# A change to a kernel

A Trainium2 kernel in Tile. Each change is traced through the code before it is run; then its result is given, and at the end why.

## The reference

~~~python
import numpy as np
import jax
import jax.numpy as jnp
def _softmax(x, axis=-1):
    return jax.nn.softmax(x, axis=axis)
def _gelu(x):
    return jax.nn.gelu(x, approximate=True)
def _silu(x):
    return jax.nn.silu(x)
def _sigmoid(x):
    return jax.nn.sigmoid(x)
def _layernorm(x, axis=-1, eps=1e-5):
    m = jnp.mean(x, axis=axis, keepdims=True)
    v = jnp.var(x, axis=axis, keepdims=True)
    return (x - m) / jnp.sqrt(v + eps)
def _scatter_add(tgt, idx, src, axis=0):
    return tgt.at[idx].add(src)
def _segment_sum(src, seg, n):
    return jax.ops.segment_sum(src, seg, n)
kernel_name = 'mk_conv_preact_d2_conv_nchw256_f8a961'
def setup_inputs(seed: int = 0):
    np.random.seed(seed)
    _w = jnp.asarray
    def _rec_inputs():
        import jax
        import jax.numpy as jnp
        _gk = jax.random.key(seed)
        x = -0.0002928 + 1 * jax.random.normal(jax.random.fold_in(_gk, 1), (4, 256, 64, 64), jnp.float32)
        return x
    x = _rec_inputs()
    def _L0_conv_setup():
        import jax, jax.numpy as jnp
        import numpy as np
        from jax import lax
        NUM_HEADS = 8
        HEAD_DIM = 32
        DIM = NUM_HEADS * HEAD_DIM
        SR = 2
        B, H, W = (4, 64, 64)
        key = jax.random.key(seed)
        ks = jax.random.split(key, 6)
        x = jax.random.normal(ks[0], (B, DIM, H, W), dtype=jnp.float32)
        Wq = jax.random.normal(ks[1], (DIM, DIM), dtype=jnp.float32) * (1.0 / np.sqrt(DIM))
        Wk = jax.random.normal(ks[2], (DIM, DIM, SR, SR), dtype=jnp.float32) * (1.0 / np.sqrt(DIM * SR * SR))
        Wv = jax.random.normal(ks[3], (DIM, DIM, SR, SR), dtype=jnp.float32) * (1.0 / np.sqrt(DIM * SR * SR))
        rel_h = jax.random.normal(ks[4], (1, NUM_HEADS, HEAD_DIM, 1, H // SR), dtype=jnp.float32)
        rel_w = jax.random.normal(ks[5], (1, NUM_HEADS, HEAD_DIM, W // SR, 1), dtype=jnp.float32)
        return {'x': x, 'Wq': Wq, 'Wk': Wk, 'Wv': Wv, 'rel_h': rel_h, 'rel_w': rel_w}
    _L0_conv_all = _L0_conv_setup()
    _L0_conv_in = {k: v for k, v in _L0_conv_all.items() if k in ('Wq', 'Wk', 'Wv', 'rel_h', 'rel_w', )}
    del _L0_conv_all
    def _L1_conv_setup():
        import jax, jax.numpy as jnp
        import numpy as np
        from jax import lax
        DIM = 256
        NUM_HEADS = 8
        AREA = 4
        HEAD_DIM = DIM // NUM_HEADS
        def _conv1x1(x, w, b):
            return jnp.einsum('bchw,oc->bohw', x, w) + b[None, :, None, None]
        def _dwconv7(x, w, b):
            y = lax.conv_general_dilated(x, w, window_strides=(1, 1), padding=[(3, 3), (3, 3)], dimension_numbers=('NCHW', 'OIHW', 'NCHW'), feature_group_count=x.shape[1])
            return y + b[None, :, None, None]
        key = jax.random.key(seed)
        ks = jax.random.split(key, 7)
        B, C, H, W = (4, DIM, 64, 64)
        x = jax.random.normal(ks[0], (B, C, H, W), dtype=jnp.float32)
        s = 0.02
        w_qkv = jax.random.normal(ks[1], (3 * C, C), dtype=jnp.float32) * s
        b_qkv = jnp.zeros((3 * C,), dtype=jnp.float32)
        w_pe = jax.random.normal(ks[2], (C, 1, 7, 7), dtype=jnp.float32) * s
        b_pe = jnp.zeros((C,), dtype=jnp.float32)
        w_proj = jax.random.normal(ks[3], (C, C), dtype=jnp.float32) * s
        b_proj = jnp.zeros((C,), dtype=jnp.float32)
        return {'x': x, 'w_qkv': w_qkv, 'b_qkv': b_qkv, 'w_pe': w_pe, 'b_pe': b_pe, 'w_proj': w_proj, 'b_proj': b_proj}
    _L1_conv_all = _L1_conv_setup()
    _L1_conv_in = {k: v for k, v in _L1_conv_all.items() if k in ('w_qkv', 'b_qkv', 'w_pe', 'b_pe', 'w_proj', 'b_proj', )}
    del _L1_conv_all
    return {
        "x": x,
        "L0_conv_Wq": _L0_conv_in["Wq"],
        "L0_conv_Wk": _L0_conv_in["Wk"],
        "L0_conv_Wv": _L0_conv_in["Wv"],
        "L0_conv_rel_h": _L0_conv_in["rel_h"],
        "L0_conv_rel_w": _L0_conv_in["rel_w"],
        "L1_conv_w_qkv": _L1_conv_in["w_qkv"],
        "L1_conv_b_qkv": _L1_conv_in["b_qkv"],
        "L1_conv_w_pe": _L1_conv_in["w_pe"],
        "L1_conv_b_pe": _L1_conv_in["b_pe"],
        "L1_conv_w_proj": _L1_conv_in["w_proj"],
        "L1_conv_b_proj": _L1_conv_in["b_proj"],
    }
def reference(x, L0_conv_Wq, L0_conv_Wk, L0_conv_Wv, L0_conv_rel_h, L0_conv_rel_w, L1_conv_w_qkv, L1_conv_b_qkv, L1_conv_w_pe, L1_conv_b_pe, L1_conv_w_proj, L1_conv_b_proj):
    import jax
    import jax.numpy as jnp
    def _L0_conv_ref(x, Wq, Wk, Wv, rel_h, rel_w):
        import jax, jax.numpy as jnp
        import numpy as np
        from jax import lax
        NUM_HEADS = 8
        HEAD_DIM = 32
        DIM = NUM_HEADS * HEAD_DIM
        SR = 2
        B, H, W = (4, 64, 64)
        b, c, h, w = x.shape
        nh, hd = (NUM_HEADS, HEAD_DIM)
        scale = hd ** (-0.5)
        dn = ('NCHW', 'OIHW', 'NCHW')
        q = jnp.einsum('oc,bchw->bohw', Wq, x).reshape(b, nh, hd, h * w)
        k = lax.conv_general_dilated(x, Wk, window_strides=(SR, SR), padding='VALID', dimension_numbers=dn).reshape(b, nh, hd, -1)
        v = lax.conv_general_dilated(x, Wv, window_strides=(SR, SR), padding='VALID', dimension_numbers=dn).reshape(b, nh, hd, -1)
        attn = jnp.einsum('bhdn,bhdm->bhnm', q, k)
        pos = (rel_h + rel_w).reshape(nh, hd, -1)
        attn = attn + jnp.einsum('bhdn,hdm->bhnm', q, pos)
        attn = jax.nn.softmax(attn * scale, axis=-1)
        out = jnp.einsum('bhdm,bhnm->bhdn', v, attn).reshape(b, c, h, w)
        return out
    def _L1_conv_ref(x, w_qkv, b_qkv, w_pe, b_pe, w_proj, b_proj):
        import jax, jax.numpy as jnp
        import numpy as np
        from jax import lax
        DIM = 256
        NUM_HEADS = 8
        AREA = 4
        HEAD_DIM = DIM // NUM_HEADS
        def _conv1x1(x, w, b):
            return jnp.einsum('bchw,oc->bohw', x, w) + b[None, :, None, None]
        def _dwconv7(x, w, b):
            y = lax.conv_general_dilated(x, w, window_strides=(1, 1), padding=[(3, 3), (3, 3)], dimension_numbers=('NCHW', 'OIHW', 'NCHW'), feature_group_count=x.shape[1])
            return y + b[None, :, None, None]
        B, C, H, W = x.shape
        N = H * W
        nh, hd, area = (NUM_HEADS, HEAD_DIM, AREA)
        Na = N // area
        Ba = B * area
        qkv = _conv1x1(x, w_qkv, b_qkv)
        qkv = qkv.reshape(B, 3 * C, N).transpose(0, 2, 1)
        qkv = qkv.reshape(Ba, Na, nh, 3, hd)
        q = qkv[:, :, :, 0, :]
        k = qkv[:, :, :, 1, :]
        v = qkv[:, :, :, 2, :]
        scale = jnp.asarray(hd, x.dtype) ** (-0.5)
        attn = jnp.einsum('bihd,bjhd->bhij', q, k) * scale
        attn = jax.nn.softmax(attn, axis=-1)
        out = jnp.einsum('bhij,bjhd->bihd', attn, v)
        out = out.reshape(B, N, C)
        v_full = v.reshape(B, N, C)
        out = out.reshape(B, H, W, C).transpose(0, 3, 1, 2)
        v_full = v_full.reshape(B, H, W, C).transpose(0, 3, 1, 2)
        out = out + _dwconv7(v_full, w_pe, b_pe)
        return _conv1x1(out, w_proj, b_proj)
    def _gn(v, G=32, eps=1e-5):
        B_, C_, H_, W_ = v.shape
        g = v.reshape(B_, G, C_ // G, H_, W_)
        m = jnp.mean(g, axis=(2, 3, 4), keepdims=True)
        s = jnp.var(g, axis=(2, 3, 4), keepdims=True)
        return ((g - m) / jnp.sqrt(s + eps)).reshape(v.shape)
    def _ln_c(v, eps=1e-6):
        m = jnp.mean(v, axis=1, keepdims=True)
        s = jnp.var(v, axis=1, keepdims=True)
        return (v - m) / jnp.sqrt(s + eps)
    def _ln_t(v, eps=1e-5):
        m = jnp.mean(v, axis=-1, keepdims=True)
        s = jnp.var(v, axis=-1, keepdims=True)
        return (v - m) / jnp.sqrt(s + eps)
    def _to_tokens(v):
        B_, C_, H_, W_ = v.shape
        return v.reshape(B_, C_, H_ * W_).transpose(0, 2, 1)
    def _from_tokens(t, like):
        B_, C_, H_, W_ = like.shape
        return t.transpose(0, 2, 1).reshape(B_, C_, H_, W_)
    x = x + _L0_conv_ref(_gn(x), L0_conv_Wq, L0_conv_Wk, L0_conv_Wv, L0_conv_rel_h, L0_conv_rel_w)
    x = x + _L1_conv_ref(_gn(x), L1_conv_w_qkv, L1_conv_b_qkv, L1_conv_w_pe, L1_conv_b_pe, L1_conv_w_proj, L1_conv_b_proj)
    return x
~~~

## The kernel

This version passes the check below. Parts that the changes do not touch are left out, as marked.

~~~python
from collections import deque
from contextlib import ExitStack
import concourse.bass as bass
import concourse.tile as tile
from concourse import mybir
from concourse.masks import make_identity
from concourse._compat import with_exitstack
FP = mybir.dt.float32
I32 = mybir.dt.int32
AF = mybir.ActivationFunctionType
ALU = mybir.AluOpType
AX = mybir.AxisListType
P = 128
B, C, HH, WW = 4, 256, 64, 64
N = HH * WW
CT = C // P
NH, HD = 8, 32
NAREA = 4
TA = N // NAREA
RA = HH // NAREA
MK = 1024
NKT = MK // P
CH = 512
NCH = N // CH
RC = CH // WW
HALO = 3
# ... lines 27 to 29 left out
NTAP = 49
EPS = 1e-5
SCALE = HD ** -0.5
# ... lines 33 to 35 left out
UNITS = 2 * NCH
@with_exitstack
def direct_path(
# ... lines 39 to 41 left out
    wq0: bass.AP,
    wk0: bass.AP,
    wv0: bass.AP,
    relh: bass.AP,
    relw: bass.AP,
    wqkv: bass.AP,
    bqkv: bass.AP,
    wpe: bass.AP,
    bpe: bass.AP,
    wproj: bass.AP,
    bproj: bass.AP,
    out: bass.AP,
    bad: bass.AP,
):
    nc = tc.nc
    V, S, G, T = nc.vector, nc.scalar, nc.gpsimd, nc.tensor
    const = ctx.enter_context(tc.tile_pool(name="const", bufs=1))
# ... lines 59 to 61 left out
    xv = x.rearrange("b (t p) n -> b p t n", p=P)
    ov = out.rearrange("b (t p) n -> b p t n", p=P)
    xmid = [[dram.tile([P, CT, CH], FP, name=f"xmid_{b}_{c}") for c in range(NCH)] for b in range(B)]
    vals = [[dram.tile([P, CT, CH], FP, name=f"vals_{b}_{c}") for c in range(NCH)] for b in range(B)]
    conv = [[dram.tile([P, CT, CH], FP, name=f"conv_{b}_{c}") for c in range(NCH)] for b in range(B)]
    def chunk_tile(name):
        return pool.tile([P, CT, CH], FP, tag="chunk", name=name, bufs=6)
    def load_chunk(b, c, name):
# ... lines 70 to 98 stand in the diff
    G.memset(gmat, 0.125)
    G.affine_select(
        out=gmat, in_=gmat, compare_op=ALU.is_ge, fill=0.0, base=0,
        pattern=[[-8, P // 8], [0, 8]], channel_multiplier=1,
    )
    G.affine_select(
# ... lines 105 to 107 left out
    gmat = gmat.rearrange("p g e -> p (g e)")
    neghalf = const.tile([P, CT], FP, name="neghalf")
    G.memset(neghalf, -0.5)
    ones = const.tile([P, HD], FP, name="ones")
    G.memset(ones, 1.0)
# ... lines 113 to 118 stand in the diff
    def at(g, j, f):
        g, j = g + int(j // NKT), int(j % NKT)
        plan.setdefault((g, j), []).append(f)
    side = deque()
    def advance():
        try:
            next(side[0])
        except StopIteration:
            side.popleft()
# ... lines 128 to 132 left out
    def stats_of(key):
        if key not in stats:
            stats[key] = pool.tile([P, CT, NCH, 6], FP, tag="st", name=f"st_{key[0]}{key[1]}", bufs=2)
        return stats[key]
    def plan_norm(key, g, j):
        name = f"{key[0]}{key[1]}"
        made = {}
        def aggregate():
            for tag, cols in (("mv", 2), ("gmean", 1), ("dev", 1), ("gvar", 1)):
                shape = [P, CT, cols] if cols > 1 else [P, CT]
                made[tag] = pool.tile(shape, FP, tag=tag, name=f"{tag}_{name}", bufs=2)
# ... lines 144 to 146 left out
        def means():
            mv, mean, dev = made["mv"], made["gmean"], made["dev"]
            ps = ps_pair(f"gm_{name}")[:, 0, :CT]
            T.matmul(ps, lhsT=gmat, rhs=mv[:, :, 0], start=True, stop=True)
            S.copy(mean, ps)
# ... lines 152 to 154 left out
        def variances():
            ps = ps_pair(f"gv_{name}")[:, 0, :CT]
            T.matmul(ps, lhsT=gmat, rhs=made["dev"], start=True, stop=True)
            S.activation(made["gvar"], ps, AF.Identity, bias=eps)
            norm = pool.tile([P, 2, CT], FP, tag="norm", name=f"norm_{name}", bufs=5)
            shift, rstd = norm[:, 0, :], norm[:, 1, :]
            G.tensor_tensor(rstd, made["gvar"], neghalf, ALU.pow)
            G.tensor_tensor(shift, made["gmean"], rstd, ALU.mult)
            G.tensor_scalar(shift, shift, -1.0, None, ALU.mult)
            norms[key] = shift, rstd
        at(g, j, aggregate)
        at(g, j + 1, means)
        at(g, j + 3, variances)
    def normalize(key, dst, src, t):
        shift, rstd = norms[key]
        S.activation(dst, src, AF.Identity, bias=shift[:, t : t + 1], scale=rstd[:, t : t + 1])
    qs, ks, vs, atts, dens, avs = {}, {}, {}, {}, {}, {}
    def k_tile(key):
        return pool.tile([P, 2, MK], FP, tag="k", name="k_" + "_".join(map(str, key)), bufs=2)
    def v_tile(key):
        return pool.tile([P, NKT, C], FP, tag="v", name="v_" + "_".join(map(str, key)), bufs=2)
    def scores(unit, j):
        q, k = unit[1](), unit[2]()
        p = [pool.tile([P, 2, CH], FP, tag="p", name="p", bufs=13) for _ in range(2)]
        pairs = [ps_pair("s"), ps_pair("s")]
        for h in range(4):
            rows = slice(HD * h, HD * h + HD)
            T.matmul(
                pairs[h // 2][:, h % 2, :], lhsT=k[rows, unit[0], j * P : (j + 1) * P], rhs=q[rows, :],
                start=True, stop=True,
            )
        for i in range(2):
            S.activation(p[i], pairs[i], AF.Exp, scale=SCALE)
        return p
    def weighted(unit, j, p, av):
        v = unit[3]()
        for h in range(4):
            T.matmul(
                av[HD * h : HD * h + HD, :], lhsT=v[:, j, unit[0] * P + HD * h : unit[0] * P + HD * h + HD],
                rhs=p[h // 2][:, h % 2, :], start=(j == 0), stop=(j == NKT - 1),
            )
    def divisors(g, p, q, first, last):
        if first:
            dens[g] = psum.tile([P, CH], FP, tag="den", name="den", bufs=1)
        for h in range(4):
            T.matmul(
                dens[g][HD * h : HD * h + HD, :], lhsT=ones,
                rhs=(p[0], q[1])[h // 2][:, h % 2, :], start=first, stop=last,
            )
    def divide(g, unit):
        den_sb = pool.tile([P, CH], FP, tag="den", name="den_sb", bufs=1)
# ... lines 206 to 211 stand in the diff
        def reciprocals():
            rb = made["rb"] = pool.tile([P, CH], FP, tag="rb", name="rb", bufs=1)
            recs = dram.tile([4, CH], FP, tag="recs", name=f"recs_{g}", bufs=4)
            V.reciprocal(few[:, 1, :], few[:, 0, :])
            V.tensor_reduce(sums[:, :, g], few, AX.X, ALU.add)
            nc.sync.dma_start(recs.rearrange("h (q n) -> (h q) n", n=CH // HD), few[:, 1, :])
            for h in range(4):
                nc.sync.dma_start(rb[HD * h : HD * h + HD, :], recs[h : h + 1, :].to_broadcast([HD, CH]))
        def multiply():
            V.tensor_mul(unit[4]()[:, unit[0], :], avs.pop(g), made["rb"])
        at(g + 1, 7, reciprocals)
        at(g + 2, 3, multiply)
    def att_of(key):
        if key not in atts:
            atts[key] = pool.tile([P, CT, CH], FP, tag="att", name="att_" + "_".join(map(str, key)), bufs=1)
        return atts[key]
    def plan_a(b, u, prep):
        key = ("A", b)
# ... lines 230 to 242 stand in the diff
            for half, part in enumerate(areas.pop(a)):
                pixels = part.rearrange("p t (i u j w) -> p t u w i j", u=2, w=2, j=32)
                for t in range(CT):
                    for i in range(2):
                        normalize(
# ... lines 248 to 250 left out
                        )
        def make_k(a):
            if a == 0:
                taps["k"] = k_tile(key)
            k, ps = taps["k"], ps_pair(f"k0ps_{b}_{a}")
# ... lines 256 to 262 stand in the diff
                    if n == 3 or n == 7 and qd == 0:
                        yield
            S.copy(k[:, :, a * 256 : (a + 1) * 256], ps[:, :, :256])
            if a == NAREA - 1:
                for qd in range(2):
                    rows = k[:, qd, :].rearrange("p (i j) -> p i j", j=32)
                    V.tensor_add(rows, rows, relh_sb[:, qd : qd + 1, :].to_broadcast([P, 32, 32]))
                    V.tensor_add(rows, rows, relw_sb[:, qd, :].unsqueeze(2).to_broadcast([P, 32, 32]))
                ks[key] = k
        def make_v(a):
            if a == 0:
                taps["v"] = v_tile(key)
            v, ps = taps["v"], ps_pair(f"v0ps_{b}_{a}")
# ... lines 276 to 282 stand in the diff
                    if n == 3 or n == 7 and m == 0:
                        yield
            S.copy(v[:, 2 * a : 2 * a + 2, :], ps[:, :, :C])
            if a == NAREA - 1:
                vs[key] = v
        for c in range(NCH):
            at(prep + c // 2, 4 * (c % 2), lambda c=c: look(c))
            at(prep + c // 2, 4 * (c % 2) + 3, lambda c=c: add_stats(c))
        plan_norm(key, prep + 4, 1)
        for a in range(NAREA):
            g = u - NAREA + a
            at(g - 1, 2, lambda a=a: load(a))
            at(g - 1, 5, lambda a=a: make_taps(a))
            at(g, 0, lambda a=a: make_k(a))
            at(g, 3, lambda a=a: make_v(a))
        xcs, hqs = {}, {}
        def fetch(c):
            hqs[c] = load_chunk(b, c, "hq")
        def norm_chunk(c):
            for t in range(CT):
                normalize(key, hqs[c][:, t, :], hqs[c][:, t, :], t)
        def make_q(c):
            hq = hqs.pop(c)
            q = pool.tile([P, 2, CH], FP, tag="q", name=f"q0_{b}_{c}", bufs=2)
# ... lines 307 to 313 stand in the diff
                if qd == 0:
                    yield
            S.copy(q, ps)
            qs["A", b, c] = q
        def load_residual(c):
            xcs[c] = load_chunk(b, c, "xc")
        def add_residual(c):
            V.tensor_add(xcs[c], xcs[c], atts["A", b, c])
        def store_chunk(c):
            xc = xcs.pop(c)
# ... lines 324 to 326 left out
        for c in range(NCH):
            g = u + 2 * c
            at(g - 2, 4, lambda c=c: fetch(c))
            at(g - 1, 1, lambda c=c: norm_chunk(c))
            at(g - 1, 4, lambda c=c: make_q(c))
            at(g + 2, 4, lambda c=c: load_residual(c))
            at(g + 3, 4, lambda c=c: add_residual(c))
            at(g + 3, 5, lambda c=c: store_chunk(c))
# ... lines 335 to 344 left out
    def plan_b(b, u):
        key = ("B", b)
        hs = {}
        def load(a):
            hs[a] = pool.tile([P, CT, TA], FP, tag="h", name=f"h1_{b}_{a}", bufs=3)
# ... lines 350 to 353 left out
                normalize(key, hs[a][:, t, :], hs[a][:, t, :], t)
        kvs = {}
        def make_k(a, qd):
            if qd == 0:
                kvs["k"] = k_tile(("B", b, a))
# ... lines 359 to 365 stand in the diff
                if half == 0:
                    yield
            S.activation(
                k[:, qd, :].rearrange("p (h n) -> p h n", h=2), ps, AF.Identity, bias=bqkv_sb[:, 1, qd : qd + 1]
            )
            if qd == 1:
                ks["B", b, a] = k
        def make_v(a, half):
            if half == 0:
                kvs["v"] = v_tile(("B", b, a))
            v, ps = kvs["v"], ps_pair(f"v1ps_{b}_{a}_{half}").rearrange("p k (m c) -> p (k m) c", m=2)
# ... lines 377 to 383 stand in the diff
                if m == 1:
                    yield
            S.copy(v[:, 4 * half : 4 * half + 4, :], ps)
            if half == 1:
                vs["B", b, a] = v
        def make_q(c):
            q = pool.tile([P, 2, CH], FP, tag="q", name=f"q1_{b}_{c}", bufs=2)
# ... lines 391 to 397 stand in the diff
                    )
                if qd == 0:
                    yield
            for qd in range(2):
                S.activation(q[:, qd, :], ps[:, qd, :], AF.Identity, bias=bqkv_sb[:, 0, qd : qd + 1])
            qs["B", b, c] = q
        for a in range(NAREA):
            g = u + 4 * a
            at(g - 6, 3, lambda a=a: load(a))
            at(g - 5, 2, lambda a=a: norm(a))
            for qd in range(2):
                at(g - 4, 1 + 4 * qd, lambda a=a, qd=qd: make_k(a, qd))
            for half in range(2):
                at(g - 2 - half, 1, lambda a=a, half=half: make_v(a, 1 - half))
        for c in range(NCH):
            at(u + 2 * c - 1, 4, lambda c=c: make_q(c))
        rest = {}
        def load_rest(c):
            cv = chunk_tile(f"cv_{b}_{c}")
            xm = chunk_tile(f"xm_{b}_{c}")
# ... lines 418 to 420 left out
        def add_conv(c):
            V.tensor_add(rest[c][0], rest[c][0], atts["B", b, c])
        def project(c):
            cv, xm = rest[c]
# ... lines 425 to 431 stand in the diff
                if to == 0:
                    yield
            for to in range(CT):
                S.activation(cv[:, to, :], ps[:, to, :], AF.Identity, bias=bproj_sb[:, to : to + 1])
            soon(1, lambda: finish(c))
        def finish(c):
            cv, xm = rest.pop(c)
            V.tensor_add(xm, xm, cv)
            nc.sync.dma_start(ov[b][:, :, c * CH : (c + 1) * CH], xm)
        for c in range(NCH):
            g = u + 2 * c
            at(g + 3, 2, lambda c=c: load_rest(c))
            at(g + 3, 4, lambda c=c: add_conv(c))
            at(g + 3, 6, lambda c=c: project(c))
# ... lines 446 to 455 left out
    def plan_values(b, c, start):
        made = {}
        def load():
            made["h"] = chunk_tile(f"hv_{b}_{c}")
            nc.sync.dma_start(made["h"], xmid[b][c])
        def norm():
            for t in range(CT):
                normalize(("B", b), made["h"][:, t, :], made["h"][:, t, :], t)
        def values():
            h = made.pop("h")
# ... lines 466 to 472 stand in the diff
                if t == 0:
                    yield
            for t in range(CT):
                S.activation(h[:, t, :], ps[:, t, :], AF.Identity, bias=bqkv_sb[:, 2, t : t + 1])
            nc.sync.dma_start(vals[b][c], h)
        when = int(start * NKT)
        at(0, when, load)
        at(0, when + 5, norm)
        at(0, when + 7, values)
    def plan_conv(b, half, t, start, pace):
# ... lines 483 to 485 left out
        def load():
            made["v"] = pool.tile([P, RH + HALO, WW], FP, tag="vin", name=f"vin_{b}_{half}_{t}", bufs=2)
# ... lines 488 to 493 left out
        def tap(dy, dx):
            y0, y1 = max(0, -dy - row), min(RH, HH - dy - row)
            x0, x1 = max(0, -dx), min(WW, WW - dx)
            up = row + dy - top
            src = made["v"][:, y0 + up : y1 + up, x0 + dx : x1 + dx]
            n = (dy + HALO) * 7 + dx + HALO
            w = wpe_sb[:, t, n : n + 1]
            if dy == 0 and dx == 0:
                made["acc"] = pool.tile([P, RH, WW], FP, tag="acc", name=f"acc_{b}_{half}_{t}", bufs=1)
                V.tensor_scalar(made["acc"], src, w, bpv_sb[:, t : t + 1], ALU.mult, ALU.add)
            else:
                dst = made["acc"][:, y0:y1, x0:x1]
                V.scalar_tensor_tensor(dst, src, w, dst, ALU.mult, ALU.add)
        def store():
# ... lines 508 to 510 left out
                    made["acc"][:, c * RC : (c + 1) * RC, :].rearrange("p r w -> p (r w)"),
                )
        when = lambda units: int((start + units) * NKT)
        at(0, when(-0.6), load)
        taps = [(0, 0)] + [
# ... lines 516 to 523 stand in the diff
        u = i * UNITS
        if layer == "A":
            units += plan_a(b, u, u - UNITS)
            ends[b] = u + UNITS
            plan_norm(("B", b), u + UNITS + 1, 7)
        else:
            units += plan_b(b, u)
    begin, pace = 22.3, 6.3
    start = begin
    for b in range(B):
        assert start >= ends[b] + 6.0
        for c in range(NCH):
            plan_values(b, c, start - 3.7 + 0.4 * c if c < 5 else start + 3.0 * (c - 4))
        for half in range(2):
            for t in range(CT):
                plan_conv(b, half, t, start, pace)
                start += pace
    later, now = {}, [0]
    def soon(steps, f):
        later.setdefault(now[0] + steps, []).append(f)
    def do(g, j):
        for f in plan.pop((g, j), []):
            task = f()
            if task is not None:
                side.append(task)
    for g, j in sorted(k for k in plan if k[0] < 0):
        do(g, j)
        while side:
            advance()
    engines = mybir.EngineType
# ... lines 554 to 564 stand in the diff
            groups = [(9, 0, 0)]
        else:
            if j % 2:
                fold(j - 1, j)
            if j == 3:
                soon(3, lambda: fold(0, 2))
            if j % 3:
                add(1, j - j % 3, j)
            groups = [(9, 0, 0), (10, 4, 3), (11, 6, 6)]
        if j == NKT - 1:
# ... lines 575 to 577 left out
            soon(step - j, lambda: divide(g, units[g]))
    before = None
    last = len(units) * NKT
    while now[0] < last or plan or later or side:
        g, j = divmod(now[0], NKT)
        if now[0] < last:
            if j == 0:
# ... lines 585 to 591 stand in the diff
            weighted(*before)
            if j == 0:
                avs[g - 1] = pool.tile([P, CH], FP, tag="av", name="av_sb", bufs=2)
                S.copy(avs[g - 1], before[3])
        before = None
        if now[0] < last:
# ... lines 598 to 600 left out
            before = units[g], j, ps[j], av
        for f in later.pop(now[0], []):
            f()
        now[0] += 1
    within = pool.tile([P, 2 * len(units)], FP, tag="p", name="within", bufs=13)
    V.tensor_scalar(within, sums.rearrange("p k g -> p (k g)"), LIMIT, None, ALU.is_le)
    least = pool.tile([P, 1], FP, tag="least", name="least", bufs=1)
    V.tensor_reduce(least, within, AX.X, ALU.min)
    ps = ps_pair("count")[0:1, 0, 0:1]
    T.matmul(ps, lhsT=least, rhs=ones[:, 0:1], start=True, stop=True)
    V.tensor_scalar(bad, ps, -1.0, float(P), ALU.mult, ALU.add)
# ... lines 612 to 615 left out
def general_path(
# ... lines 617 to 619 left out
    wq0: bass.AP,
    wk0: bass.AP,
    wv0: bass.AP,
    relh: bass.AP,
    relw: bass.AP,
    wqkv: bass.AP,
    bqkv: bass.AP,
    wpe: bass.AP,
    bpe: bass.AP,
    wproj: bass.AP,
    bproj: bass.AP,
    out: bass.AP,
):
    nc = tc.nc
    V, S, G, T = nc.vector, nc.scalar, nc.gpsimd, nc.tensor
    const = ctx.enter_context(tc.tile_pool(name="gconst", bufs=1))
    pool = ctx.enter_context(tc.tile_pool(name="gwork", bufs=1))
    psum = ctx.enter_context(tc.tile_pool(name="gpsum", bufs=1, space=bass.MemoryType.PSUM))
    xv = x.rearrange("b (t p) n -> b p t n", p=P)
    ov = out.rearrange("b (t p) n -> b p t n", p=P)
    def load_x(b):
        tiles = []
        for a in range(NAREA):
            xt = pool.tile([P, CT, TA], FP, tag="x", name=f"x_{a}", bufs=5)
            nc.sync.dma_start(xt, xv[bass.ds(b, 1)].rearrange("o p t n -> p (o t) n")[:, :, a * TA : (a + 1) * TA])
            tiles.append(xt)
        return tiles
    wq0_sb = const.tile([P, CT, C], FP, name="wq0_sb")
    wk0_sb = const.tile([P, CT, 4, C], FP, name="wk0_sb")
    wv0_sb = const.tile([P, CT, 4, C], FP, name="wv0_sb")
    wqkv_sb = const.tile([P, CT, 3, C], FP, name="wqkv_sb")
    wp_sb = const.tile([P, CT, C], FP, name="wp_sb")
    S.dma_start(wk0_sb, wk0.rearrange("(t p) k o -> p t k o", p=P))
    S.dma_start(wv0_sb, wv0.rearrange("(t p) k o -> p t k o", p=P))
    S.dma_start(wq0_sb, wq0.rearrange("(t p) o -> p t o", p=P))
    relh_sb = const.tile([P, CT, 32], FP, name="relh_sb")
    relw_sb = const.tile([P, CT, 32], FP, name="relw_sb")
    S.dma_start(relh_sb, relh.rearrange("(t p) j -> p t j", p=P))
    S.dma_start(relw_sb, relw.rearrange("(t p) j -> p t j", p=P))
    G.dma_start(wqkv_sb, wqkv.rearrange("(t p) k o -> p t k o", p=P))
    G.dma_start(wp_sb, wproj.rearrange("(t p) o -> p t o", p=P))
    wpe_sb = const.tile([P, CT, 49], FP, name="wpe_sb")
    G.dma_start(wpe_sb, wpe.rearrange("(t p) k -> p t k", p=P))
    bqkv_sb = const.tile([P, 3, CT], FP, name="bqkv_sb")
    G.dma_start(bqkv_sb, bqkv.rearrange("k (t p) -> p k t", p=P))
    bpe_sb = const.tile([P, CT], FP, name="bpe_sb")
    G.dma_start(bpe_sb, bpe.rearrange("(t p) -> p t", p=P))
    bproj_sb = const.tile([P, CT], FP, name="bproj_sb")
    G.dma_start(bproj_sb, bproj.rearrange("(t p) -> p t", p=P))
    bv_row = const.tile([1, C], FP, name="bv_row")
    G.dma_start(bv_row, bqkv[2:3, :])
# ... lines 671 to 673 left out
    G.memset(gmat, 0.125)
    G.affine_select(
# ... lines 676 to 678 left out
    G.affine_select(
# ... lines 680 to 684 left out
    G.memset(neghalf, -0.5)
    ones_row = const.tile([1, P], FP, name="ones_row")
    G.memset(ones_row, 1.0)
# ... lines 688 to 695 left out
    T.matmul(bv_ps[:, :C], lhsT=ones_row, rhs=bv_row, start=True, stop=True)
# ... lines 697 to 702 left out
    def group_stats(st, name):
# ... lines 704 to 707 left out
        T.matmul(mean_ps[:, :CT], lhsT=gmat, rhs=mv[:, :, 0], start=True, stop=True)
# ... lines 709 to 715 left out
        T.matmul(var_ps[:, :CT], lhsT=gmat, rhs=dev, start=True, stop=True)
# ... lines 717 to 719 left out
        G.tensor_tensor(rstd, var, neghalf, ALU.pow)
# ... lines 721 to 734 left out
    def pair_tiles(tag, cols, bufs, name):
        return [pool.tile([P, cols], FP, tag=tag, name=f"{name}_{s}", bufs=bufs) for s in range(2)]
    def k_tiles(name):
        tiles = pair_tiles("k", MK, 6, name)
        for kt in tiles:
            G.memset(kt[32:33, :], 1.0)
            G.memset(kt[96:97, :], 1.0)
        return tiles
    def v_tile(name):
        v = pool.tile([P, NKT, NH // 2, 3, HD], FP, tag="v", name=name, bufs=2)
        for kt in range(NKT):
            G.memset(v[:, kt, :, 1, :], 1.0)
        return v
    def by_head_pairs(ap):
        return ap.rearrange("p (g e d) -> p g e d", e=2, d=HD)
    def spread_heads(tiles, cols, ps, bias):
        for i in range(4):
            dst = tiles[i % 2][64 * (i // 2) : 64 * (i // 2) + 32, cols]
            rows = slice(32 * i, 32 * i + 32)
            if bias is None:
                (S.copy if i < 2 else V.tensor_copy)(dst, ps[rows, :])
            elif i < 2:
                S.activation(dst, ps[rows, :], AF.Identity, bias=bias[rows, :])
            else:
                V.tensor_scalar_add(dst, ps[rows, :], bias[rows, :])
    def project_heads(tiles, cols, w, h, hcols, bias, name, wide=False):
        ps = ps_any(name, wide)
        for t in range(CT):
            T.matmul(ps, lhsT=w[:, t, :], rhs=h[:, t, hcols], start=(t == 0), stop=(t == CT - 1))
        spread_heads(tiles, cols, ps, bias)
    def max_item(u, n):
        qt, half = n // 2, n % 2
# ... lines 767 to 769 left out
        for i in range(2):
            T.matmul(
# ... lines 772 to 776 left out
        V.tensor_reduce(u.mx[:, qt, :, half], s, AX.X, ALU.max)
    def max_join(u):
        u.nm = pool.tile([P, 4, 2], FP, tag="nm", name="nm", bufs=2)
        V.tensor_reduce(u.nm, u.mx, AX.X, ALU.max, negate=True)
    def max_rows(u):
        ps = ps_small("nm_rows")
        for i in range(2):
            r = 32 + 64 * i
            for qt in range(4):
                T.matmul(
# ... lines 787 to 789 left out
            S.copy(u.q[r : r + 1, :], ps[r : r + 1, :])
    def probs(u, kt):
        s = ps_wide("s_exp")
        for i in range(2):
            rows = slice(64 * i, 64 * i + 33)
            T.matmul(
# ... lines 796 to 799 left out
        S.activation(p, s, AF.Exp, scale=SCALE)
        return p
    def weighted(u, av, kt, p):
        for i in range(2):
            T.matmul(
# ... lines 805 to 807 left out
    def divide(u, av):
        rc = pool.tile([P, CH], FP, tag="rc", name="rc", bufs=2)
        for i in range(2):
            o = slice(64 * i + 32 * u.s, 64 * i + 32 * u.s + 32)
            d = slice(64 * i + 32 - 32 * u.s, 64 * i + 64 - 32 * u.s)
            V.reciprocal(rc[o, :], av[d, :])
            row = 32 * (u.s + 2 * i)
            V.tensor_mul(u.att[row : row + 32, u.qd, :], av[o, :], rc[o, :])
    def attend(groups, side):
        units = [PairUnit(g, g % 2, s) for g in range(len(groups)) for s in range(2)]
# ... lines 818 to 820 left out
        open_unit(units[0])
        for n in range(8):
            max_item(units[0], n)
        max_join(units[0])
        max_rows(units[0])
        for ui, u in enumerate(units):
            nx = units[ui + 1] if ui + 1 < len(units) else None
            u.v, u.att = u.v_of(), u.att_of()
            av = psum.tile([P, CH], FP, tag="av", name="av", bufs=1)
            todo = side.get(ui, [])
# ... lines 831 to 854 left out
    def layer0(b, xs):
        st = stats_tile(f"st0")
        for a in range(NAREA):
            for half in range(2):
                add_stats(st, xs[a], a, half)
# ... lines 860 to 862 left out
        for a in range(NAREA):
            h = pool.tile([P, CT, RP * WW], FP, tag="h", name=f"h_0kv_{a}", bufs=2)
            taps = h[:, :, :TA].rearrange("p t (u w n) -> p t u w n", u=2, w=2)
            pixels = xs[a].rearrange("p t (i u j w) -> p t u w i j", u=2, w=2, j=32)
# ... lines 867 to 872 left out
            for qd in range(2):
                ps = ps_any(f"k0ps_{a}_{qd}", True)[:, :256]
                for n in range(8):
                    t, u, w = n // 4, n // 2 % 2, n % 2
                    T.matmul(
                        ps, lhsT=wk0_sb[:, t, 2 * u + w, qd * P : (qd + 1) * P],
# ... lines 879 to 882 left out
                V.tensor_add(kp, ps.rearrange("p (i j) -> p i j", j=32), relh_sb[:, qd : qd + 1, :].to_broadcast([P, 8, 32]))
                for i in range(4):
                    rows = slice(32 * i, 32 * i + 32)
                    dst = ks[qd][i % 2][64 * (i // 2) : 64 * (i // 2) + 32, a * 256 : (a + 1) * 256]
                    V.tensor_add(
                        dst.rearrange("p (i j) -> p i j", j=32), kp[rows],
                        relw_sb[rows, qd, 8 * a : 8 * a + 8].unsqueeze(2).to_broadcast([32, 8, 32]),
                    )
            for m in range(2):
                ps = ps_any(f"v0ps_{a}_{m}", True)[:, :C]
                for n in range(8):
                    t, u, w = n // 4, n // 2 % 2, n % 2
                    T.matmul(
                        ps, lhsT=taps[:, t, u, w, m * P : (m + 1) * P],
                        rhs=wv0_sb[:, t, 2 * u + w, :], start=(n == 0), stop=(n == 7),
                    )
                S.copy(v[:, 2 * a + m, :, 0::2, :], by_head_pairs(ps))
        st1 = stats_tile(f"st1")
        hs, qs, atts = {}, {}, {}
        def make_h(a):
            hs[a] = normed(xs, mean, rstd, a * RA, (a + 1) * RA, f"0_{a}")
        def make_q(g, wide=False):
            c, qd = g // 2, g % 2
            qs[g] = pair_tiles("q", CH, 4, f"q0_{g}")
            project_heads(
                qs[g], slice(0, CH), wq0_sb[:, :, qd * P : (qd + 1) * P], hs[c // 2],
                slice((c % 2) * CH, (c % 2 + 1) * CH), None, f"q0ps_{g}", wide,
# ... lines 910 to 914 left out
        def add_residual(c):
            a, half = c // 2, c % 2
            xc = xs[a][:, :, half * CH : (half + 1) * CH]
            G.tensor_tensor(xc, xc, atts[c], ALU.add)
        def finish(c):
            add_stats(st1, xs[c // 2], c // 2, c % 2)
# ... lines 921 to 924 left out
        side = {u: [] for u in range(2 * ngroups)}
        for a in range(1, NAREA):
            side[8 * a - 4].append(lambda a=a: make_h(a))
        for g in range(1, ngroups):
            side[2 * g - 2].append(lambda g=g: make_q(g))
        for c in range(7):
            side[4 * c + 4].append(lambda c=c: add_residual(c))
            side[4 * c + 5].append(lambda c=c: finish(c))
        make_h(0)
        make_q(0, True)
        attend(groups, side)
# ... lines 936 to 938 left out
    def layer1(b, xs, st):
# ... lines 940 to 943 left out
        def make_h(a):
            hs[a] = normed(xs, mean, rstd, *rows_of(a), f"1_{a}")
        def own(a, c0, n):
            off = (a * RA - rows_of(a)[0]) * WW + c0
            return slice(off, off + n)
        def make_q(g, wide=False):
            a, half, qd = g // 4, g // 2 % 2, g % 2
            qs[g] = pair_tiles("q", CH, 4, f"q1_{g}")
            project_heads(
                qs[g], slice(0, CH), wqkv_sb[:, :, 0, qd * P : (qd + 1) * P], hs[a],
                own(a, half * CH, CH), bqkv_sb[:, 0, qd : qd + 1], f"q1ps_{g}", wide,
            )
        def make_k(a, qd, half, wide=False):
            if half == 0:
                ks[a, qd] = k_tiles(f"k1_{a}_{qd}")
            project_heads(
                ks[a, qd], slice(half * CH, (half + 1) * CH), wqkv_sb[:, :, 1, qd * P : (qd + 1) * P],
                hs[a], own(a, half * CH, CH), bqkv_sb[:, 1, qd : qd + 1],
                f"k1ps_{a}_{qd}_{half}", wide,
            )
        def make_v(a, m, wide=False):
            if m == 0:
                vs[a] = v_tile(f"v1_{a}")
            ps = ps_any(f"v1ps_{a}_{m}", wide)
            for n in range(2):
                for t in range(CT):
                    T.matmul(
                        ps[:, n * C : (n + 1) * C], lhsT=hs[a][:, t, own(a, (2 * m + n) * P, P)],
                        rhs=wqkv_sb[:, t, 2, :], start=(t == 0), stop=(t == CT - 1),
# ... lines 973 to 978 left out
        def make_pad(a, t):
            r0, r1 = rows_of(a)
            pad = pool.tile([P, RP, PW], FP, tag=f"pad{t}", name=f"pad_{a}_{t}", bufs=1)
            pads[a, t] = pad
            G.memset(pad, 0.0)
            for lo in range(r0, r1, 8):
                hi = min(lo + 8, r1)
                n = (hi - lo) * WW
                ps = ps_small(f"pad_ps_{a}_{t}_{lo}")
                for tt in range(CT):
                    T.matmul(
                        ps[:, :n], lhsT=wqkv_sb[:, tt, 2, t * P : (t + 1) * P],
# ... lines 991 to 993 left out
                at = lo - (a * RA - HALO)
                S.activation(
                    pad[:, at : at + hi - lo, HALO : HALO + WW],
                    ps[:, :n].rearrange("p (r w) -> p r w", w=WW),
                    AF.Identity, bias=bqkv_sb[:, 2, t : t + 1],
                )
        def tap(a, n):
            dy, dx = n // 7, n % 7
            if n == 0:
                for t in range(CT):
                    accs[a, t] = pool.tile([P, TA], FP, tag=f"acc{t}", name=f"acc_{a}_{t}", bufs=1)
            src = [pads[a, t][:, dy : dy + RA, dx : dx + WW] for t in range(CT)]
            acc = [accs[a, t].rearrange("p (r w) -> p r w", w=WW) for t in range(CT)]
            w = [wpe_sb[:, t, n : n + 1] for t in range(CT)]
            if n == 0:
                V.tensor_scalar(acc[0], src[0], w[0], bpe_sb[:, 0:1], ALU.mult, ALU.add)
                S.activation(acc[1], src[1], AF.Identity, bias=bpe_sb[:, 1:2], scale=w[1])
                return
            V.scalar_tensor_tensor(acc[0], src[0], w[0], acc[0], ALU.mult, ALU.add)
            tmp = pool.tile([P, TA], FP, tag="tmp", name="tmp", bufs=2)
            S.activation(tmp.rearrange("p (r w) -> p r w", w=WW), src[1], AF.Copy, scale=w[1])
            G.tensor_tensor(accs[a, 1], accs[a, 1], tmp, ALU.add)
# ... lines 1016 to 1019 left out
        def finish(a, half):
            cols = slice(half * CH, (half + 1) * CH)
            for t in range(CT):
                acc = accs[a, t][:, cols]
                G.tensor_tensor(acc, acc, atts[2 * a + half][:, t, :], ALU.add)
            o = att_tile(f"o_{a}_{half}")
            for to in range(CT):
                ps = ps_small(f"ops_{a}_{half}_{to}")
                for t in range(CT):
                    T.matmul(
# ... lines 1030 to 1045 left out
        side = {u: [] for u in range(2 * ngroups)}
# ... lines 1047 to 1067 left out
        for half in range(2):
# ... lines 1069 to 1073 left out
        for half in range(2):
            finish(NAREA - 1, half)
    with tc.For_i(0, B, 1) as b:
        xs = load_x(b)
# ... lines 1078 to 1120 left out
~~~

## The check

Each version is built for the chip and then run in the instruction-level simulator with its race detector on. The run must end, and the outputs must be finite and agree with the reference within bounds. A version can fail by a data race, a semaphore race, a deadlock, NaN or inf, wrong values, a read of memory that it has not written, or a refusal by the build. The simulator fills memory that was never written with NaN and refuses most reads of bytes that still belong to an earlier tile. Tile gives a tile its slot at its first write; tiles of one tag take their slots in the order in which the code first writes them, while other ready work may be reordered; a deadlock over slots is found when the kernel is built.

## Change 1, to the kernel above

~~~diff
--- before.py
+++ after.py
@@ -70,29 +70,31 @@
         xc = chunk_tile(f"{name}_{b}_{c}")
         nc.sync.dma_start(xc, xv[b][:, :, c * CH : (c + 1) * CH])
         return xc
-    first = [load_chunk(0, c, "xs") for c in range(4)]
+    first = [pool.tile([P, CT, CH], FP, tag="p", name=f"first_{c}", bufs=13) for c in range(NCH)]
+    for c in range(NCH):
+        nc.sync.dma_start(first[c], xv[0][:, :, c * CH : (c + 1) * CH])
     wq0_sb = const.tile([P, CT, C], FP, name="wq0_sb")
     wk0_sb = const.tile([P, CT, 4, C], FP, name="wk0_sb")
     wv0_sb = const.tile([P, CT, 4, C], FP, name="wv0_sb")
     wqkv_sb = const.tile([P, CT, 3, C], FP, name="wqkv_sb")
     wp_sb = const.tile([P, CT, C], FP, name="wp_sb")
-    S.dma_start(wk0_sb, wk0.rearrange("(t p) k o -> p t k o", p=P))
-    S.dma_start(wv0_sb, wv0.rearrange("(t p) k o -> p t k o", p=P))
-    S.dma_start(wq0_sb, wq0.rearrange("(t p) o -> p t o", p=P))
+    nc.sync.dma_start(wk0_sb, wk0.rearrange("(t p) k o -> p t k o", p=P))
+    nc.sync.dma_start(wv0_sb, wv0.rearrange("(t p) k o -> p t k o", p=P))
+    nc.sync.dma_start(wq0_sb, wq0.rearrange("(t p) o -> p t o", p=P))
     relh_sb = const.tile([P, CT, 32], FP, name="relh_sb")
     relw_sb = const.tile([P, CT, 32], FP, name="relw_sb")
-    S.dma_start(relh_sb, relh.rearrange("(t p) j -> p t j", p=P))
-    S.dma_start(relw_sb, relw.rearrange("(t p) j -> p t j", p=P))
-    G.dma_start(wqkv_sb, wqkv.rearrange("(t p) k o -> p t k o", p=P))
-    G.dma_start(wp_sb, wproj.rearrange("(t p) o -> p t o", p=P))
+    nc.sync.dma_start(relh_sb, relh.rearrange("(t p) j -> p t j", p=P))
+    nc.sync.dma_start(relw_sb, relw.rearrange("(t p) j -> p t j", p=P))
+    nc.sync.dma_start(wqkv_sb, wqkv.rearrange("(t p) k o -> p t k o", p=P))
+    nc.sync.dma_start(wp_sb, wproj.rearrange("(t p) o -> p t o", p=P))
     wpe_sb = const.tile([P, CT, NTAP], FP, name="wpe_sb")
-    G.dma_start(wpe_sb, wpe.rearrange("(t p) k -> p t k", p=P))
+    nc.sync.dma_start(wpe_sb, wpe.rearrange("(t p) k -> p t k", p=P))
     bqkv_sb = const.tile([P, 3, CT], FP, name="bqkv_sb")
-    G.dma_start(bqkv_sb, bqkv.rearrange("k (t p) -> p k t", p=P))
+    nc.sync.dma_start(bqkv_sb, bqkv.rearrange("k (t p) -> p k t", p=P))
     bpe_sb = const.tile([P, CT], FP, name="bpe_sb")
-    G.dma_start(bpe_sb, bpe.rearrange("(t p) -> p t", p=P))
+    nc.sync.dma_start(bpe_sb, bpe.rearrange("(t p) -> p t", p=P))
     bproj_sb = const.tile([P, CT], FP, name="bproj_sb")
-    G.dma_start(bproj_sb, bproj.rearrange("(t p) -> p t", p=P))
+    nc.sync.dma_start(bproj_sb, bproj.rearrange("(t p) -> p t", p=P))
     bpv_sb = const.tile([P, CT], FP, name="bpv_sb")
     V.tensor_add(bpv_sb, bpe_sb, bqkv_sb[:, 2, :])
     gmat = const.tile([P, P // 8, 8], FP, name="gmat")
@@ -113,6 +115,10 @@
     eps = const.tile([P, 1], FP, name="eps")
     G.memset(eps, EPS)
     sums = const.tile([P, 2, len(BLOCKS) * UNITS], FP, name="sums")
+    def product(out, lhsT, rhs, start, stop):
+        for i in range(4):
+            cols = slice(HD * i, HD * i + HD)
+            T.matmul(out[cols, :], lhsT=lhsT[:, cols], rhs=rhs, start=start, stop=stop)
     def ps_pair(name):
         return psum.tile([P, 2, CH], FP, tag="s", name=name, bufs=3)
     plan = {}
@@ -206,6 +212,13 @@
         few = pool.tile([P, 2, CH // HD], FP, tag="few", name="few", bufs=2)
         rows = dram.tile([4, CH], FP, tag="rows", name=f"rows_{g}", bufs=4)
         S.copy(den_sb, dens.pop(g))
+        if g == len(units) - 1:
+            rb = pool.tile([P, CH], FP, tag="p", name="rb", bufs=13)
+            V.reciprocal(rb, den_sb)
+            V.tensor_mul(unit[4]()[:, unit[0], :], avs.pop(g), rb)
+            V.tensor_reduce(sums[:, 0, g : g + 1], den_sb, AX.X, ALU.add)
+            V.tensor_reduce(sums[:, 1, g : g + 1], rb, AX.X, ALU.add)
+            return
         nc.sync.dma_start(rows, den_sb[0:P:HD, :])
         nc.sync.dma_start(few[:, 0, :], rows.rearrange("h (q n) -> (h q) n", n=CH // HD))
         made = {}
@@ -230,13 +243,13 @@
         areas = {}
         seen = {}
         def look(c):
-            seen[c] = first[c] if b == 0 and c < len(first) else load_chunk(b, c, "xs")
+            seen[c] = first[c] if b == 0 else load_chunk(b, c, "xs")
         def add_stats(c):
             for t in range(CT):
                 V.bn_stats(out=stats_of(key)[:, t, c, :], in_=seen[c][:, t, :])
         taps = {}
         def load(a):
-            areas[a] = [load_chunk(b, 2 * a + half, "xa") for half in range(2)]
+            areas[a] = [first[2 * a + half] if b == 0 else load_chunk(b, 2 * a + half, "xa") for half in range(2)]
         def make_taps(a):
             h = pool.tile([P, CT, TA], FP, tag="h", name=f"taps_{b}_{a}", bufs=3)
             taps[a] = h.rearrange("p t (u w n) -> p t u w n", u=2, w=2)
@@ -256,7 +269,7 @@
             for qd in range(2):
                 for n in range(8):
                     t, i, w = n // 4, n // 2 % 2, n % 2
-                    T.matmul(
+                    product(
                         ps[:, qd, :256], lhsT=wk0_sb[:, t, 2 * i + w, qd * P : (qd + 1) * P],
                         rhs=taps[a][:, t, i, w], start=(n == 0), stop=(n == 7),
                     )
@@ -276,7 +289,7 @@
             for m in range(2):
                 for n in range(8):
                     t, i, w = n // 4, n // 2 % 2, n % 2
-                    T.matmul(
+                    product(
                         ps[:, m, :C], lhsT=taps[a][:, t, i, w, m * P : (m + 1) * P],
                         rhs=wv0_sb[:, t, 2 * i + w, :], start=(n == 0), stop=(n == 7),
                     )
@@ -307,7 +320,7 @@
             ps = ps_pair(f"q0ps_{b}_{c}")
             for qd in range(2):
                 for t in range(CT):
-                    T.matmul(
+                    product(
                         ps[:, qd, :], lhsT=wq0_sb[:, t, qd * P : (qd + 1) * P], rhs=hq[:, t, :],
                         start=(t == 0), stop=(t == CT - 1),
                     )
@@ -359,7 +372,7 @@
             k, ps = kvs["k"], ps_pair(f"k1ps_{b}_{a}_{qd}")
             for half in range(2):
                 for t in range(CT):
-                    T.matmul(
+                    product(
                         ps[:, half, :], lhsT=wqkv_sb[:, t, 1, qd * P : (qd + 1) * P],
                         rhs=hs[a][:, t, half * CH : (half + 1) * CH], start=(t == 0), stop=(t == CT - 1),
                     )
@@ -377,7 +390,7 @@
             for m in range(4):
                 kt = 4 * half + m
                 for t in range(CT):
-                    T.matmul(
+                    product(
                         ps[:, m, :], lhsT=hs[a][:, t, kt * P : (kt + 1) * P],
                         rhs=wqkv_sb[:, t, 2, :], start=(t == 0), stop=(t == CT - 1),
                     )
@@ -391,7 +404,7 @@
             ps = ps_pair(f"q1ps_{b}_{c}")
             for qd in range(2):
                 for t in range(CT):
-                    T.matmul(
+                    product(
                         ps[:, qd, :], lhsT=wqkv_sb[:, t, 0, qd * P : (qd + 1) * P],
                         rhs=hs[c // 2][:, t, (c % 2) * CH : (c % 2 + 1) * CH],
                         start=(t == 0), stop=(t == CT - 1),
@@ -425,7 +438,7 @@
             ps = ps_pair(f"ops_{b}_{c}")
             for to in range(CT):
                 for t in range(CT):
-                    T.matmul(
+                    product(
                         ps[:, to, :], lhsT=wp_sb[:, t, to * P : (to + 1) * P], rhs=cv[:, t, :],
                         start=(t == 0), stop=(t == CT - 1),
                     )
@@ -466,7 +479,7 @@
             ps = ps_pair(f"vals_ps_{b}_{c}")
             for t in range(CT):
                 for tt in range(CT):
-                    T.matmul(
+                    product(
                         ps[:, t, :], lhsT=wqkv_sb[:, tt, 2, t * P : (t + 1) * P], rhs=h[:, tt, :],
                         start=(tt == 0), stop=(tt == CT - 1),
                     )
@@ -516,8 +529,8 @@
             (dy, dx) for dy in range(-HALO, HALO + 1) for dx in range(-HALO, HALO + 1) if dy or dx
         ]
         for n, (dy, dx) in enumerate(taps):
-            at(0, when((pace - 0.3) * n / NTAP), lambda dy=dy, dx=dx: tap(dy, dx))
-        at(0, when(pace - 0.3), store)
+            at(0, when((pace - 0.6) * n / NTAP), lambda dy=dy, dx=dx: tap(dy, dx))
+        at(0, when(pace - 0.6), store)
     units = []
     ends = {}
     for i, (layer, b) in enumerate(BLOCKS):
@@ -554,11 +567,12 @@
     ctx.enter_context(
         tc.manual_schedule(engines={engines.PE, engines.Activation, engines.DVE, engines.Pool, engines.SP})
     )
+    def free(g):
+        return g + 1 < begin or g > start
     def sum_up(g, j, ps):
         add = lambda i, to, j: soon(1, lambda: V.tensor_add(ps[to][i], ps[to][i], ps[j][i]))
         fold = lambda to, j: G.dma_start(ps[to][0], ps[j][0], accum_op=ALU.add)
-        free = g + 1 < begin or g > start
-        if free:
+        if free(g):
             if j:
                 add(0, 0, j)
                 add(1, 0, j)
@@ -585,7 +599,8 @@
                 ps = {}
             ps[j] = scores(units[g], j)
         do(g, j)
-        for _ in range(1 + (len(side) > 2)):
+        rooms = (0, 2, 4, 5, 7) if free(g) else (0, 4, 5, 6, 7)
+        for _ in range((j in rooms or len(side) > 2) + (len(side) > 4)):
             if side:
                 advance()
         if before is not None:
~~~

### Trace

1. Diff order.
   - `first`: eight tiles `[P, CT, CH]` under tag "p" (13 slots) replace four under "chunk".
   - Weight and bias loads move to `nc.sync`.
   - `product` splits one matmul into four of 32 output partitions. It is used in A `make_k`, `make_v`, `make_q`, B `make_k`, `make_v`, `make_q`, `project` and `values`.
   - `divide` gets a branch for `g == len(units) - 1`, with `rb` under tag "p".
   - `look` and `load` of batch 0 use `first`.
   - Tap pace and `store` go from 0.3 to 0.6.
   - `free` becomes a function.
   - The number of `advance()` calls per step now depends on `rooms` and `len(side)`.

2. `product`: `out[cols, :]` starts at partition 0, 32, 64, 96, and `lhsT[:, cols]` is [128, 32]. Does a `start` of one part clear another part's bits? The Trainium skill's PSUM page says `first_mm` clears the 2 KiB bank only on the written quadrants. Each part owns one quadrant, and each gets its start before its adds. In B `make_v`, m=0 and m=1 share a bank, but m=0 has both its terms before m=1 starts. The sums stay the same.

3. `first`: a tile is 2*512*4 = 4096 bytes, equal to a p tile, so the "p" slots do not grow. Block 0 has u=0; `look` runs from g=-16, `load(3)` at (-2,2), `make_taps(3)` at (-2,5). All readers are issued before step 0. Then `scores` takes two tiles per step: five slots are free and the eight others release after reads already issued. There is no cycle.

4. Loads on sync: each const tile has one writer and its readers depend on it. `bqkv` gives 128*6 short runs over 16 engines, far from 65,535. Closed.

5. Last divide, g=127: final `start` is 22.3+16*6.3 = 123.1, so 127 is free and the divide comes at step 8*127+9 = (128,1). `avs[127]` is written at (128,0). `den_sb` has the sum on all 32 rows of each head, so `rb` needs no broadcast. The att tile of c=7 is first written here; c=6's last reader `add_conv(6)` is at (127,4), and g=126 multiplies at (128,3), before `add_conv(7)` at (129,4). Both columns of `sums` for g=127 are written. They now sum 512 values rather than 16; LIMIT is in left-out lines. `few` and `rows` are never written there, so they take no slot.

6. Taps at `(pace - 0.6) * n / NTAP` end at 5.7 units and the next `acc` begins at 6.3. The store and the next load share a step, on different tiles. Closed.

7. Side queue. A generator with one yield needs two advances. Formerly there was at least one advance per step. In non-free groups (22 to 123), j=1, 2, 3 now give none unless more than two tasks wait. Which results have a fixed deadline? q, k and v are fetched through `unit[2]()` and the like, whose bodies, with lines 128 to 132, are left out. `vals[b][c]` is written by `values` and read by the `load` of `plan_conv` at a fixed step.

8. Do the printed figures need a draining lookup for q? `make_q(7)` of block 0 is queued at (13,4) behind `make_v` of A1, queued at (13,3) with four advances. In the old code it completes after scores(14,0). Since the old code passes, the lookup for q must advance the side queue on demand. Late q is therefore not the failure.

9. Batch 0, chunk 4: `when` = int(20.2*8) = 161, values at 168 = (21,0), conv load at int(21.7*8) = 173. Free rooms (0,2,4,5,7) give advances at 168 and 170. Written before 173.

10. Batch 1: start 47.5. Values are queued at 357 (44,5), 360 (45,0), 363 (45,3), 366 (45,6), 370 (46,2). Conv load of half 0 is at int(46.9*8) = 375 = (46,7). It holds RH+3 = 35 rows, so it needs three rows of chunk 4. BLOCKS is left out; the assert and the conv deadlines point to A0, A1, A2, B0 with B0 at u=48. Its `make_k` come at (44,1) and (44,5), `make_v` at (45,1) and (46,1); `make_q(7)` of A2 is at (45,4).

11. New pace by hand.
   - 44: j4, j5 finish k1; j6, j7 finish k2.
   - 45: j0 v0; j1 (three waiting) v0 done; j2 none; j3 (three) v1; j4 v1 done; j5, j6 `make_v` done; j7 first half of v2.
   - (46,0): the q lookup drains v2 and q. Then j0 gives v3 one advance.
   - j1: two waiting, none. j2: v4 joins, three waiting, v3 done. j3: two waiting, none. j4, j5 `make_v` done. j6: first half of v4.
   - j7: `do(46,7)` issues the conv load, and only after it comes the second advance, which holds `nc.sync.dma_start(vals[b][c], h)`.

12. The same window at the old pace: v3 done at (46,1), `make_v` at j2 and j3, v4 at j4 and j5, so chunk 4 was written before (46,7). The old order closes and the new one does not.

13. Consequence: in program order `vals_1_4` is read before its first write. Tile orders by traced accesses, so the read has no writer to wait on. `vals[b][c]` has its own tile per batch and chunk, so nothing older stands there. Lines 488 to 493 hold the load's DMAs and could hide a drain; no printed line does.

14. Weighing: PSUM splitting, the "p" tiles and the last divide close. The thinned advances leave `values(4)` of batch 1 one advance short of the conv load. It is fixed by trace order rather than timing, and rests on the inferred block order and the unseen lookup. The forecast is a read of DRAM bytes never written, with NaN as its other possible face.

Verdict before the run: it reads memory that it has not written, or goes out of bounds (chance of passing: 40 in 100).

### Result

The version produced NaN or inf.

~~~text
NonfiniteError: vals_1_4_114 has 24576 nan elements, 100%
~~~

## Trying a fix

Steps 10 to 13 found this fault: `vals_1_4` is read by batch 1's half 0 load before `values(4)` reaches its store. The 24576 NaN elements are 128 partitions by 3 halo rows by 64 columns. A repair must finish that store before the load in the trace.

~~~diff
--- before.py
+++ after.py
@@ -127,4 +127,5 @@
         plan.setdefault((g, j), []).append(f)
     side = deque()
+    valued = set()
     def advance():
         try:
@@ -489,4 +490,5 @@
                 S.activation(h[:, t, :], ps[:, t, :], AF.Identity, bias=bqkv_sb[:, 2, t : t + 1])
             nc.sync.dma_start(vals[b][c], h)
+            valued.add((b, c))
         when = int(start * NKT)
         at(0, when, load)
@@ -498,4 +500,6 @@
         top, bottom = max(0, row - HALO), min(HH, row + RH + HALO)
         def load():
+            while (b, 4 + 3 * half) not in valued:
+                advance()
             made["v"] = pool.tile([P, RH + HALO, WW], FP, tag="vin", name=f"vin_{b}_{half}_{t}", bufs=2)
             for c in range(top // RC, (bottom - 1) // RC + 1):
~~~

Half 0 needs chunks up to 4 and half 1 up to 7; the queue is first in, first out, so the last chunk implies the others. Both are queued before their loads in every batch, so the loop ends. Each drained generator finishes before the next takes its PSUM tile. The added risk is a slot cycle from work traced earlier, or a later fault that the NaN hid. Neither shows in the printed lines; the thinned advances stay. Chance of passing: 85 in 100.

The patched version passed the check.

The run confirms that the patch cures the fault: each load now advances the queue until the stores of the values it reads are traced, and the thinned advances stay; it was not run on a chip. What it gives up is the spreading of queued work at a step where the drain acts. "Half 0 needs chunks up to 4" rests on the left-out `RH`. An earlier start in `plan_values` is another place to mend.

## Why change 1 failed

Tile orders a read only after writes traced before it. A store inside a queued generator is traced when `advance()` reaches it, while the load is traced at its planned step. The old `1 + (len(side) > 2)` gave every step at least one advance, and by hand it finished chunk 4 at (46,5). A chip would be harmed too: by the code, the load does not wait for the store traced after it, so it takes whatever the DRAM holds.

The trace in hindsight. The forecast named the right fault; the check reported it as NaN, the other face that step 14 gave, and not as the refused read of the verdict line. Steps 10 to 12 decided it, and the reported count confirms step 10's three rows of chunk 4. Step 13 left open whether the unprinted load lines drain the side queue; the result shows that they do not save this read. Step 8's draining lookup for q and step 10's block order A0, A1, A2, B0 were inferences from left-out lines; the named tile and the count fit both but do not prove them. Step 5's time for the last divide and its LIMIT remark also rest on left-out lines. Step 9 leaves out the work already queued: on the same inferred lookup and block order, `values(3)` of batch 0 still takes the advance at 168, so chunk 4 gets those at 170 and 172. Its conclusion, written before 173, stands, with one step to spare. The trace named no second fault, and the patched version showed none.

To carry over. When a change thins the calls that advance a queue of generators, recount, with the work already queued, in which step each queued write is traced against every reader planned at a fixed step, since a read traced first has no writer to wait for.
